# Hot-table split by tile parity, reordered bank turns, and a start-up table split shared between the scalar and vector engines

A Trainium2 kernel in raw Bass, reviewed for correctness before it was run.

## The reference

~~~python
import numpy as np
import jax
import jax.numpy as jnp
def _softmax(x, axis=-1):
    return jax.nn.softmax(x, axis=axis)
def _gelu(x):
    return jax.nn.gelu(x, approximate=True)
def _silu(x):
    return jax.nn.silu(x)
def _sigmoid(x):
    return jax.nn.sigmoid(x)
def _layernorm(x, axis=-1, eps=1e-05):
    m = jnp.mean(x, axis=axis, keepdims=True)
    v = jnp.var(x, axis=axis, keepdims=True)
    return (x - m) / jnp.sqrt(v + eps)
def _scatter_add(tgt, idx, src, axis=0):
    return tgt.at[idx].add(src)
def _segment_sum(src, seg, n):
    return jax.ops.segment_sum(src, seg, n)
kernel_name = 'mk_dlrm_tower_d1_rec_r8_815cc1'
def setup_inputs(seed: int=0):
    np.random.seed(seed)
    _w = jnp.asarray
    def _rec_inputs():
        import jax
        import jax.numpy as jnp
        _tk = jax.random.key(seed)
        ids = jnp.stack([jax.random.randint(jax.random.fold_in(_tk, 200 + f), (2048,), 0, v, jnp.int32) for f, v in enumerate([125000, 12500, 12500, 1250, 1250, 12500, 1250, 12500, 1000, 12500, 1250, 1250, 12500, 1250, 1000, 1250, 12500, 1000, 12500, 1250, 1250, 1000, 1000, 1250, 1000, 1250])], axis=1)
        tbl_0 = 0.05 * jax.random.normal(jax.random.fold_in(_tk, 500 + 0), (125000, 128), jnp.float32)
        tbl_1 = 0.05 * jax.random.normal(jax.random.fold_in(_tk, 500 + 1), (12500, 128), jnp.float32)
        tbl_2 = 0.05 * jax.random.normal(jax.random.fold_in(_tk, 500 + 2), (12500, 128), jnp.float32)
        tbl_3 = 0.05 * jax.random.normal(jax.random.fold_in(_tk, 500 + 3), (1250, 128), jnp.float32)
        tbl_4 = 0.05 * jax.random.normal(jax.random.fold_in(_tk, 500 + 4), (1250, 128), jnp.float32)
        tbl_5 = 0.05 * jax.random.normal(jax.random.fold_in(_tk, 500 + 5), (12500, 128), jnp.float32)
        tbl_6 = 0.05 * jax.random.normal(jax.random.fold_in(_tk, 500 + 6), (1250, 128), jnp.float32)
        tbl_7 = 0.05 * jax.random.normal(jax.random.fold_in(_tk, 500 + 7), (12500, 128), jnp.float32)
        tbl_8 = 0.05 * jax.random.normal(jax.random.fold_in(_tk, 500 + 8), (1000, 128), jnp.float32)
        tbl_9 = 0.05 * jax.random.normal(jax.random.fold_in(_tk, 500 + 9), (12500, 128), jnp.float32)
        tbl_10 = 0.05 * jax.random.normal(jax.random.fold_in(_tk, 500 + 10), (1250, 128), jnp.float32)
        tbl_11 = 0.05 * jax.random.normal(jax.random.fold_in(_tk, 500 + 11), (1250, 128), jnp.float32)
        tbl_12 = 0.05 * jax.random.normal(jax.random.fold_in(_tk, 500 + 12), (12500, 128), jnp.float32)
        tbl_13 = 0.05 * jax.random.normal(jax.random.fold_in(_tk, 500 + 13), (1250, 128), jnp.float32)
        tbl_14 = 0.05 * jax.random.normal(jax.random.fold_in(_tk, 500 + 14), (1000, 128), jnp.float32)
        tbl_15 = 0.05 * jax.random.normal(jax.random.fold_in(_tk, 500 + 15), (1250, 128), jnp.float32)
        tbl_16 = 0.05 * jax.random.normal(jax.random.fold_in(_tk, 500 + 16), (12500, 128), jnp.float32)
        tbl_17 = 0.05 * jax.random.normal(jax.random.fold_in(_tk, 500 + 17), (1000, 128), jnp.float32)
        tbl_18 = 0.05 * jax.random.normal(jax.random.fold_in(_tk, 500 + 18), (12500, 128), jnp.float32)
        tbl_19 = 0.05 * jax.random.normal(jax.random.fold_in(_tk, 500 + 19), (1250, 128), jnp.float32)
        tbl_20 = 0.05 * jax.random.normal(jax.random.fold_in(_tk, 500 + 20), (1250, 128), jnp.float32)
        tbl_21 = 0.05 * jax.random.normal(jax.random.fold_in(_tk, 500 + 21), (1000, 128), jnp.float32)
        tbl_22 = 0.05 * jax.random.normal(jax.random.fold_in(_tk, 500 + 22), (1000, 128), jnp.float32)
        tbl_23 = 0.05 * jax.random.normal(jax.random.fold_in(_tk, 500 + 23), (1250, 128), jnp.float32)
        tbl_24 = 0.05 * jax.random.normal(jax.random.fold_in(_tk, 500 + 24), (1000, 128), jnp.float32)
        tbl_25 = 0.05 * jax.random.normal(jax.random.fold_in(_tk, 500 + 25), (1250, 128), jnp.float32)
        _rk = jax.random.fold_in(_tk, 7)
        r_dense_features = -0.000520686 + 1.00062 * jax.random.normal(jax.random.fold_in(_rk, 101), (2048, 128), jnp.float32)
        W_top1 = 0.0405887 * jax.random.normal(jax.random.fold_in(_tk, 801), (607, 512), jnp.float32)
        W_top2 = 0.0441942 * jax.random.normal(jax.random.fold_in(_tk, 802), (512, 256), jnp.float32)
        W_top3 = 0.0625 * jax.random.normal(jax.random.fold_in(_tk, 803), (256, 1), jnp.float32)
        b_top1 = jnp.zeros((512,), jnp.float32)
        b_top2 = jnp.zeros((256,), jnp.float32)
        return (r_dense_features, ids, tbl_0, tbl_1, tbl_2, tbl_3, tbl_4, tbl_5, tbl_6, tbl_7, tbl_8, tbl_9, tbl_10, tbl_11, tbl_12, tbl_13, tbl_14, tbl_15, tbl_16, tbl_17, tbl_18, tbl_19, tbl_20, tbl_21, tbl_22, tbl_23, tbl_24, tbl_25, W_top1, b_top1, W_top2, b_top2, W_top3)
    r_dense_features, ids, tbl_0, tbl_1, tbl_2, tbl_3, tbl_4, tbl_5, tbl_6, tbl_7, tbl_8, tbl_9, tbl_10, tbl_11, tbl_12, tbl_13, tbl_14, tbl_15, tbl_16, tbl_17, tbl_18, tbl_19, tbl_20, tbl_21, tbl_22, tbl_23, tbl_24, tbl_25, W_top1, b_top1, W_top2, b_top2, W_top3 = _rec_inputs()
    def _L0_rec_setup():
        import jax, jax.numpy as jnp
        import numpy as np
        B, F, D = (2048, 26, 128)
        key = jax.random.key(seed)
        k1, k2 = jax.random.split(key)
        dense_features = jax.random.normal(k1, (B, D), dtype=jnp.float32)
        sparse_values = jax.random.normal(k2, (B, F, D), dtype=jnp.float32)
        return {'dense_features': dense_features, 'sparse_values': sparse_values}
    _L0_rec_all = _L0_rec_setup()
    _L0_rec_in = {k: v for k, v in _L0_rec_all.items() if k in ()}
    del _L0_rec_all
    return {'r_dense_features': r_dense_features, 'ids': ids, 'tbl_0': tbl_0, 'tbl_1': tbl_1, 'tbl_2': tbl_2, 'tbl_3': tbl_3, 'tbl_4': tbl_4, 'tbl_5': tbl_5, 'tbl_6': tbl_6, 'tbl_7': tbl_7, 'tbl_8': tbl_8, 'tbl_9': tbl_9, 'tbl_10': tbl_10, 'tbl_11': tbl_11, 'tbl_12': tbl_12, 'tbl_13': tbl_13, 'tbl_14': tbl_14, 'tbl_15': tbl_15, 'tbl_16': tbl_16, 'tbl_17': tbl_17, 'tbl_18': tbl_18, 'tbl_19': tbl_19, 'tbl_20': tbl_20, 'tbl_21': tbl_21, 'tbl_22': tbl_22, 'tbl_23': tbl_23, 'tbl_24': tbl_24, 'tbl_25': tbl_25, 'W_top1': W_top1, 'b_top1': b_top1, 'W_top2': W_top2, 'b_top2': b_top2, 'W_top3': W_top3}
def reference(r_dense_features, ids, tbl_0, tbl_1, tbl_2, tbl_3, tbl_4, tbl_5, tbl_6, tbl_7, tbl_8, tbl_9, tbl_10, tbl_11, tbl_12, tbl_13, tbl_14, tbl_15, tbl_16, tbl_17, tbl_18, tbl_19, tbl_20, tbl_21, tbl_22, tbl_23, tbl_24, tbl_25, W_top1, b_top1, W_top2, b_top2, W_top3):
    import jax
    import jax.numpy as jnp
    def _L0_rec_ref(dense_features, sparse_values):
        import jax, jax.numpy as jnp
        import numpy as np
        B, F, D = (2048, 26, 128)
        sd = jnp.einsum('bfd,bd->bf', sparse_values, dense_features)
        ss = jnp.einsum('bfd,bgd->bfg', sparse_values, sparse_values)
        iu, ju = jnp.triu_indices(F, k=1)
        pairs = ss[:, iu, ju]
        return jnp.concatenate([dense_features, sd, pairs], axis=1)
    e = jnp.stack([tbl_0[ids[:, 0]], tbl_1[ids[:, 1]], tbl_2[ids[:, 2]], tbl_3[ids[:, 3]], tbl_4[ids[:, 4]], tbl_5[ids[:, 5]], tbl_6[ids[:, 6]], tbl_7[ids[:, 7]], tbl_8[ids[:, 8]], tbl_9[ids[:, 9]], tbl_10[ids[:, 10]], tbl_11[ids[:, 11]], tbl_12[ids[:, 12]], tbl_13[ids[:, 13]], tbl_14[ids[:, 14]], tbl_15[ids[:, 15]], tbl_16[ids[:, 16]], tbl_17[ids[:, 17]], tbl_18[ids[:, 18]], tbl_19[ids[:, 19]], tbl_20[ids[:, 20]], tbl_21[ids[:, 21]], tbl_22[ids[:, 22]], tbl_23[ids[:, 23]], tbl_24[ids[:, 24]], tbl_25[ids[:, 25]]], axis=1)
    z = _L0_rec_ref(r_dense_features, e)
    z = z.reshape(z.shape[0], -1)
    h = jnp.concatenate([z, r_dense_features], axis=1)
    h = jnp.maximum(h @ W_top1 + b_top1, 0.0)
    h = jnp.maximum(h @ W_top2 + b_top2, 0.0)
    y = h @ W_top3
    return y
_drawn_inputs = setup_inputs
def setup_inputs(seed=0):
    import zlib
    import numpy as np
    out = dict(_drawn_inputs(seed))
    spreads = {'b_top1': (0.0, 0.1), 'b_top2': (0.0, 0.1)}
    factors = {}
    for name, (base, spread) in spreads.items():
        noise = np.random.default_rng([zlib.crc32(name.encode()), seed]).standard_normal(out[name].shape)
        drawn = base * np.exp(spread * noise) if base else spread * noise
        out[name] = jnp.asarray(drawn.astype(out[name].dtype))
    for name, factor in factors.items():
        out[name] = (out[name] * factor).astype(out[name].dtype)
    return out
~~~

## The kernel before

This version passed the check below.

~~~python
from contextlib import ExitStack
import numpy as np
import concourse.bass as bass
import concourse.mybir as mybir
P = 128
def build(nc, io):
    fp32, i32, bf16, fp16 = mybir.dt.float32, mybir.dt.int32, mybir.dt.bfloat16, mybir.dt.float16
    ALU = mybir.AluOpType
    ACT = mybir.ActivationFunctionType
    B, D = io["r_dense_features"].shape
    FIELDS = io["ids"].shape[1]
    N1, N2 = io["W_top2"].shape
    TILES = B // P
    NF = 1 + FIELDS
    PAD = 32
    PER = P // PAD
    PAIRS = NF * (NF - 1) // 2
    C1, C2 = N1 // P, N2 // P
    ZC = -(-PAIRS // P)
    zrows = [min(P, PAIRS - c * P) for c in range(ZC)]
    assert TILES % 2 == 0 and TILES >= 6 and D == P
    V, K = 1000, 125
    CH = V // K
    hot = [1 + i for i in range(FIELDS) if io[f"tbl_{i}"].shape[0] == V][-5:]
    HOT = len(hot)
    HA = 3
    hot_of = (hot[:HA], hot[HA:])
    H0, H1 = hot[0] - 1, hot[-1]
    cold = [f for f in range(NF) if f not in hot]
    groups = [cold[i:i + 4] for i in range(0, len(cold), 4)]
    assert len(groups) == 6 and HOT == 5 and V <= 2048
    TURNS = ((0, "onehot", 2, 4, "ids"), (1, "onehot", 3, 5, "ids"))
    BEFORE = 3
    AHEAD = {"onehot": 1, "ids": 2}
    def turn(b, t, what):
        at = TURNS[b].index(what)
        n = BEFORE + len(TURNS[b]) * t + at
        if isinstance(t, int):
            for s in range(max(0, t - 2), t + 1):
                for w in TURNS[b] if s < t else TURNS[b][:at]:
                    n -= w in AHEAD and s + AHEAD[w] >= TILES
        return n
    def ids_turn(b, t):
        return turn(b, t - 2, "ids") if not isinstance(t, int) or t > 1 else 2 * t
    def onehot_turn(b, t):
        return turn(b, t - 1, "onehot") if not isinstance(t, int) or t > 0 else 1
    pieces, at = [], 0
    for f in range(NF - 1):
        g = f + 1
        while g < NF:
            n = min(NF - g, P - at % P)
            pieces.append((f, g, n, at // P, at % P))
            at, g = at + n, g + n
    BY_POOL = 10
    HALF = 8
    HALVES = P // PER // HALF
    def progressions(fs):
        i = 0
        while i < len(fs):
            step = fs[i + 1] - fs[i] if i + 1 < len(fs) else 1
            n = 1
            while i + n < len(fs) and fs[i + n] - fs[i + n - 1] == step:
                n += 1
            yield i, fs[i], n, step
            i += n
    ctx = ExitStack()
    with ctx:
        def sb(name, shape, dt=fp32):
            return ctx.enter_context(nc.sbuf_tensor(name, shape, dt))
        def sem(name):
            return ctx.enter_context(nc.semaphore(name))
        ids = sb("ids_all", [P, TILES * FIELDS], i32)
        idx = [sb(f"idx{u}", [P, FIELDS], i32) for u in range(2)]
        ids16 = [sb(f"ids16_{u}", [P, H1 - H0], fp16) for u in range(2)]
        rows = [sb(f"rows{u}", [P, NF * D]) for u in range(2)]
        dense = sb("dense", [P, TILES * D])
        ident = sb("ident", [P, P])
        ident16 = sb("ident16", [P, P], fp16)
        table = sb("table", [K, HOT * CH * D])
        parts = [sb(f"table_part{i}", [K, HOT * CH * D], bf16) for i in range(3)]
        row_of = sb("row_of", [P, CH], i32)
        row_of_f = sb("row_of_f", [P, CH])
        idsb = sb("idsb", [P, HOT * P], fp16)
        onehot = sb("onehot", [K, CH * HOT * P], bf16)
        feats = [sb(f"feats{u}", [P, P * PAD]) for u in range(2)]
        denseT = [sb(f"denseT{u}", [P, P]) for u in range(2)]
        dots = [sb(f"dots{u}", [PAD, (NF - 1) * P]) for u in range(2)]
        z = [sb(f"z{u}", [P, ZC * P]) for u in range(2)]
        w1a = sb("w1a", [P, N1])
        w1b = sb("w1b", [P, N1])
        w1d = sb("w1d", [P, N1])
        w1z = sb("w1z", [P, ZC * N1])
        w2 = sb("w2", [P, C1 * N2])
        w3 = sb("w3", [P, C2])
        b1 = sb("b1", [P, C1])
        b2 = sb("b2", [P, C2])
        h1 = sb("h1", [P, C1 * P])
        h2 = sb("h2", [P, C2 * P])
        y = sb("y", [P, TILES])
        tp = [ctx.enter_context(nc.psum_tensor(f"tp{b}", [P, 512], fp32)) for b in range(2)]
        gp = [ctx.enter_context(nc.psum_tensor(f"gp{b}", [P, HALF * P], fp32)) for b in range(2)]
        h1p = ctx.enter_context(nc.psum_tensor("h1p", [P, C1 * P], fp32))
        h2p = ctx.enter_context(nc.psum_tensor("h2p", [P, 512], fp32))
        yp = h2p[:, C2 * P:C2 * P + TILES]
        ids_loaded = sem("ids_loaded")
        dense_loaded = sem("dense_loaded")
        table_loaded = [sem(f"table_loaded{s}") for s in range(HOT)]
        weights_loaded = sem("weights_loaded")
        row_of_ready = sem("row_of_ready")
        ident_ready = sem("ident_ready")
        setup_done = sem("setup_done")
        table_split = sem("table_split")
        w1d_ready = sem("w1d_ready")
        idx_staged = sem("idx_staged")
        dense_staged = sem("dense_staged")
        ids16_staged = sem("ids16_staged")
        tiles_begun = sem("tiles_begun")
        gathered = [[sem(f"gathered{u}_{i}") for i in range(len(groups))] for u in range(2)]
        tp_ready = [sem(f"tp_ready{b}") for b in range(2)]
        tp_copied = [sem(f"tp_copied{b}") for b in range(2)]
        onehot_ready = sem("onehot_ready")
        gram_ready = sem("gram_ready")
        gram_copied_dve = sem("gram_copied_dve")
        gram_copied_act = sem("gram_copied_act")
        packed = [sem(f"packed{u}") for u in range(2)]
        packed_by_pool = sem("packed_by_pool")
        h1_ready = sem("h1_ready")
        h1_relu = sem("h1_relu")
        h2_ready = sem("h2_ready")
        h2_relu = sem("h2_relu")
        y_ready = sem("y_ready")
        y_copied = sem("y_copied")
        stored = sem("stored")
        w1 = io["W_top1"]
        weight_loads = [
            (w1a[:, :], w1[0:D, :]),
            (w1b[:, :], w1[D + PAIRS:, :]),
            *[(w1z[0:n, c * N1:(c + 1) * N1], w1[D + c * P:D + c * P + n, :]) for c, n in enumerate(zrows)],
            (w2[:, :].rearrange("p (c n) -> p c n", c=C1), io["W_top2"].rearrange("(c p) n -> p c n", p=P)),
            (w3[:, :], io["W_top3"].rearrange("(c p) o -> p (c o)", p=P)),
            (b1[:, :], io["b_top1"].rearrange("(c p) -> p c", p=P)),
            (b2[:, :], io["b_top2"].rearrange("(c p) -> p c", p=P)),
        ]
        block = ctx.enter_context(nc.Block())
        def over_tiles(eng, tile, between=None):
            tile(0, 0, 0)
            tile(1, 0, 1)
            if between:
                between()
            with eng.Fori(1, TILES // 2 - 1) as k:
                tile(0, k, 2 * k)
                tile(1, k, 2 * k + 1)
            tile(0, TILES // 2 - 1, TILES - 2)
            tile(1, TILES // 2 - 1, TILES - 1)
        def there(t):
            return not isinstance(t, int) or 0 <= t < TILES
        def pack_piece(eng, u, piece, done):
            f, g, n, c, r0 = piece
            eng.dma_start(z[u][r0:r0 + n, c * P:(c + 1) * P], dots[u][g:g + n, f * P:(f + 1) * P]) \
               .then_inc(done, 16)
        @block.sync
        def _(sp):
            sp.dma_start(ids[:, :], io["ids"].rearrange("(p t) f -> p (t f)", p=P)).then_inc(ids_loaded, 16)
            for s, f in enumerate(hot):
                sp.dma_start(table[:, s * CH * D:(s + 1) * CH * D].rearrange("k (c d) -> k c d", c=CH),
                             io[f"tbl_{f - 1}"].rearrange("(c k) d -> k c d", k=K)).then_inc(table_loaded[s], 16)
                if s == 0:
                    sp.dma_start(dense[:, :], io["r_dense_features"].rearrange("(p t) d -> p (t d)", p=P)) \
                      .then_inc(dense_loaded, 16)
            def pack(u, k, t):
                sp.wait_ge(gram_copied_dve, HALVES * (t + 1) + 2)
                sp.wait_ge(gram_copied_act, HALVES * (t + 1) + 2)
                last = isinstance(t, int) and t == TILES - 1
                for piece in pieces[:-BY_POOL] if last else pieces:
                    pack_piece(sp, u, piece, packed[u])
            over_tiles(sp, pack)
            sp.wait_ge(y_copied, 1)
            sp.dma_start(io["out"].rearrange("(p t) o -> p (t o)", p=P), y[:, :]).then_inc(stored, 16)
            sp.wait_ge(stored, 16)
        @block.gpsimd
        def _(pool):
            def gather(u, k, t):
                pool.wait_ge(idx_staged, t + 1).then_inc(tiles_begun, 1)
                for i, group in enumerate(groups):
                    for f in group:
                        if f:
                            pool.indirect_dma_start(
                                rows[u][:, f * D:(f + 1) * D], None, io[f"tbl_{f - 1}"][:, :],
                                bass.IndirectOffsetOnAxis(idx[u][:, f - 1:f], 0)).then_inc(gathered[u][i], 16)
            pool.iota(row_of[:, :], [[K, CH]], base=0, channel_multiplier=1).then_inc(row_of_ready, 1)
            pool.memset(ident[:, :], 0.0).then_inc(ident_ready, 1)
            pool.wait_ge(ident_ready, 1)
            pool.affine_select(out=ident[:, :], in_=ident[:, :], compare_op=ALU.not_equal, fill=1.0, base=0,
                               pattern=[[-1, P]], channel_multiplier=1).then_inc(ident_ready, 1)
            over_tiles(pool, gather)
            pool.wait_ge(gram_copied_dve, HALVES * TILES + 2)
            pool.wait_ge(gram_copied_act, HALVES * TILES + 2)
            for piece in pieces[-BY_POOL:]:
                pack_piece(pool, 1, piece, packed_by_pool)
        def copy_gram(copy, u, h, js):
            dst = dots[u][:, :].rearrange("g (f c j) -> g c f j", f=NF - 1, j=PER)
            src = gp[h % 2][:, :].rearrange("p (c n) -> p c n", c=HALF)
            for j in js:
                last = copy(dst[0:NF, h * HALF:(h + 1) * HALF, :, j],
                            src[j * PAD:j * PAD + NF, :, j * (NF - 1):(j + 1) * (NF - 1)])
            return last
        def copy_features(copy, u, b, fs):
            src = tp[b][:, :].rearrange("d (f b) -> d f b", b=P)
            dst = feats[u][:, :].rearrange("d (b f) -> d f b", f=PAD)
            for at, f, n, step in progressions(fs):
                last = copy(dst[:, f:f + (n - 1) * step + 1:step, :], src[:, at:at + n, :])
            return last
        def copy_onehot_features(copy, eng, b, u, t):
            eng.wait_ge(tp_ready[b], onehot_turn(b, t) + 1)
            copy_features(copy, u, b, hot_of[b]).then_inc(tp_copied[b], 1)
        def copy_ids(copy, eng, b, t):
            eng.wait_ge(tp_ready[b], ids_turn(b, t) + 1)
            n = len(hot_of[b]) * P
            copy(idsb[:, b * HA * P:b * HA * P + n], tp[b][:, 0:n]).then_inc(tp_copied[b], 1)
        @block.vector
        def _(dve):
            copy = dve.tensor_copy
            def stage_rows(u, t):
                copy(idx[u][:, :], ids[:, bass.ds(t * FIELDS, FIELDS)]).then_inc(idx_staged, 1)
            def stage_dense(u, t):
                copy(rows[u][:, 0:D], dense[:, bass.ds(t * D, D)]).then_inc(dense_staged, 1)
            def stage_ids16(u, t):
                copy(ids16[u][:, :], ids[:, bass.ds(t * FIELDS + H0, H1 - H0)]).then_inc(ids16_staged, 1)
            def make_onehot(t):
                dve.wait_ge(tp_copied[0], ids_turn(0, t) + 2)
                dve.wait_ge(tp_copied[1], ids_turn(1, t) + 2)
                for c in range(CH):
                    last = dve.tensor_scalar(onehot[:, c * HOT * P:(c + 1) * HOT * P], idsb[0:K, :],
                                             row_of_f[0:K, c:c + 1], None, ALU.is_equal)
                last.then_inc(onehot_ready, 1)
            dve.sem_inc(tp_copied[0], 1)
            dve.sem_inc(gram_copied_dve, 2)
            dve.wait_ge(ids_loaded, 16)
            for u in range(2):
                stage_rows(u, u)
            for u in range(2):
                stage_ids16(u, u)
            for u in range(2):
                dve.memset(feats[u][:, :].rearrange("d (b f) -> d b f", f=PAD)[:, :, NF:], 0.0).then_inc(setup_done, 1)
            dve.wait_ge(ident_ready, 2)
            copy(ident16[:, :], ident[:, :]).then_inc(setup_done, 1)
            dve.wait_ge(row_of_ready, 1)
            copy(row_of_f[:, :], row_of[:, :]).then_inc(setup_done, 1)
            dve.wait_ge(setup_done, 4)
            dve.wait_ge(dense_loaded, 16)
            for u in range(2):
                stage_dense(u, u)
            copy_ids(copy, dve, 0, 0)
            make_onehot(0)
            hi, mid, lo = parts
            for s in range(HOT):
                cols = slice(s * CH * D, (s + 1) * CH * D)
                dve.wait_ge(table_loaded[s], 16)
                copy(hi[:, cols], table[:, cols]).then_inc(table_split, 1)
                dve.wait_ge(table_split, 4 * s + 1)
                dve.tensor_tensor(table[:, cols], table[:, cols], hi[:, cols], ALU.subtract).then_inc(table_split, 1)
                dve.wait_ge(table_split, 4 * s + 2)
                copy(mid[:, cols], table[:, cols]).then_inc(table_split, 1)
                dve.wait_ge(table_split, 4 * s + 3)
                dve.tensor_tensor(lo[:, cols], table[:, cols], mid[:, cols], ALU.subtract).then_inc(table_split, 1)
            copy_onehot_features(copy, dve, 0, 0, 0)
            copy_ids(copy, dve, 0, 1)
            make_onehot(1)
            dve.wait_ge(weights_loaded, 16 * len(weight_loads))
            dve.tensor_tensor(w1d[:, :], w1a[:, :], w1b[:, :], ALU.add).then_inc(w1d_ready, 1)
            def relu2(t):
                dve.wait_ge(h2_ready, t + 1)
                for c in range(C2):
                    dve.tensor_scalar(h2[:, c * P:(c + 1) * P], h2p[:, c * P:(c + 1) * P], b2[:, c:c + 1], 0.0,
                                      ALU.add, ALU.max).then_inc(h2_relu, 1)
            def tile(u, k, t):
                if there(t + 2):
                    stage_ids16(u, t + 2)
                def transposed(i):
                    dve.wait_ge(tp_ready[0], turn(0, t, i) + 1)
                    if i == 0:
                        copy(denseT[u][:, :], tp[0][:, 0:P])
                    copy_features(copy, u, 0, groups[i]).then_inc(tp_copied[0], 1)
                transposed(0)
                if there(t + 1):
                    copy_onehot_features(copy, dve, 0, 1 - u, t + 1)
                transposed(2)
                if there(t - 2):
                    relu2(t - 2)
                transposed(4)
                if there(t + 2):
                    copy_ids(copy, dve, 0, t + 2)
                for h in range(HALVES):
                    dve.wait_ge(gram_ready, HALVES * t + h + 1)
                    copy_gram(copy, u, h, (0, 1)).then_inc(gram_copied_dve, 1)
                    if h == 0 and there(t + 2):
                        stage_rows(u, t + 2)
                        stage_dense(u, t + 2)
                        make_onehot(t + 2)
            over_tiles(dve, tile)
            relu2(TILES - 2)
            relu2(TILES - 1)
            dve.wait_ge(y_ready, TILES)
            copy(y[:, :], yp).then_inc(y_copied, 1)
        @block.scalar
        def _(act):
            with nc.allow_non_contiguous_dma(reason="biases and W_top3: a few words per partition, once"):
                for dst, src in weight_loads:
                    act.dma_start(dst, src).then_inc(weights_loaded, 16)
            act.sem_inc(tp_copied[1], 1)
            act.sem_inc(gram_copied_act, 2)
            act.wait_ge(setup_done, 4)
            def copy(dst, src):
                return act.activation(dst, src, ACT.Copy)
            copy_ids(copy, act, 1, 0)
            copy_onehot_features(copy, act, 1, 0, 0)
            copy_ids(copy, act, 1, 1)
            def relu1(t):
                act.wait_ge(h1_ready, t + 1)
                for c in range(C1):
                    act.activation(h1[:, c * P:(c + 1) * P], h1p[:, c * P:(c + 1) * P], ACT.Relu,
                                   bias=b1[:, c:c + 1]).then_inc(h1_relu, 1)
            def tile(u, k, t):
                if there(t - 2):
                    relu1(t - 2)
                for what in TURNS[1]:
                    if what == "onehot":
                        if there(t + 1):
                            copy_onehot_features(copy, act, 1, 1 - u, t + 1)
                    elif what == "ids":
                        if there(t + 2):
                            copy_ids(copy, act, 1, t + 2)
                    else:
                        act.wait_ge(tp_ready[1], turn(1, t, what) + 1)
                        copy_features(copy, u, 1, groups[what]).then_inc(tp_copied[1], 1)
                for h in range(HALVES):
                    act.wait_ge(gram_ready, HALVES * t + h + 1)
                    copy_gram(copy, u, h, (2, 3)).then_inc(gram_copied_act, 1)
            def weights_here():
                act.wait_ge(weights_loaded, 16 * len(weight_loads))
            over_tiles(act, tile, weights_here)
            relu1(TILES - 2)
            relu1(TILES - 1)
        @block.tensor
        def _(pe):
            def broadcast_ids(u, t):
                pe.wait_ge(ids16_staged, t + 1)
                for b in range(2):
                    pe.wait_ge(tp_copied[b], ids_turn(b, t) + 1)
                    for s, f in enumerate(hot_of[b]):
                        n = f - 1 - H0
                        last = pe.matmul(tp[b][:, s * P:(s + 1) * P], ids16[u][:, n:n + 1].to_broadcast([P, P]),
                                         ident16[:, :], start=True, stop=True)
                    last.then_inc(tp_ready[b], 1)
            def onehot_products(t):
                pe.wait_ge(onehot_ready, t + 1)
                for b in range(2):
                    pe.wait_ge(tp_copied[b], onehot_turn(b, t) + 1)
                    for s in range(len(hot_of[b])):
                        for c in range(CH):
                            for i, part in enumerate(parts):
                                at = ((b * HA + s) * CH + c) * D
                                hots = (c * HOT + b * HA + s) * P
                                last = pe.matmul(tp[b][:, s * P:(s + 1) * P], part[:, at:at + D],
                                                 onehot[:, hots:hots + P], start=c == 0 and i == 0,
                                                 stop=c == CH - 1 and i == 2)
                    last.then_inc(tp_ready[b], 1)
            def transposes(u, k, t, i):
                b = 0 if i in TURNS[0] else 1
                if i == 0:
                    pe.wait_ge(dense_staged, t + 1)
                pe.wait_ge(gathered[u][i], 16 * sum(f > 0 for f in groups[i]) * (k + 1))
                pe.wait_ge(tp_copied[b], turn(b, t, i) + 1)
                for m, f in enumerate(groups[i]):
                    last = pe.transpose(tp[b][:, m * P:(m + 1) * P], rows[u][:, f * D:(f + 1) * D], ident[:, :])
                last.then_inc(tp_ready[b], 1)
            def gram(u, t):
                pe.wait_ge(tp_copied[0], turn(0, t, 4) + 2)
                pe.wait_ge(tp_copied[1], turn(1, t, 5) + 2)
                batch = feats[u][:, :].rearrange("d (b f) -> d b f", f=PAD)
                for h in range(HALVES):
                    pe.wait_ge(gram_copied_dve, HALVES * t + h + 1)
                    pe.wait_ge(gram_copied_act, HALVES * t + h + 1)
                    for c in range(HALF):
                        b = (h * HALF + c) * PER
                        last = pe.matmul(gp[h % 2][0:P - PAD + NF, c * P:c * P + PER * (NF - 1)],
                                         feats[u][:, b * PAD:(b + PER - 1) * PAD + NF], batch[:, b:b + PER, 0:NF - 1],
                                         start=True, stop=True)
                    last.then_inc(gram_ready, 1)
            def layer1(u, k):
                last = u == 1 and isinstance(k, int) and k == TILES // 2 - 1
                pe.wait_ge(packed[u], 16 * (len(pieces) * (k + 1) - (BY_POOL if last else 0)))
                if last:
                    pe.wait_ge(packed_by_pool, 16 * BY_POOL)
                for c in range(C1):
                    n = slice(c * P, (c + 1) * P)
                    pe.matmul(h1p[:, n], w1d[:, n], denseT[u][:, :], start=True, stop=False)
                    for q in range(ZC):
                        last = pe.matmul(h1p[:, n], w1z[0:zrows[q], q * N1 + c * P:q * N1 + (c + 1) * P],
                                         z[u][0:zrows[q], q * P:(q + 1) * P], start=False, stop=q == ZC - 1)
                last.then_inc(h1_ready, 1)
            def layer2(t):
                pe.wait_ge(h1_relu, C1 * (t + 1))
                for c in range(C2):
                    for q in range(C1):
                        last = pe.matmul(h2p[:, c * P:(c + 1) * P], w2[:, q * N2 + c * P:q * N2 + (c + 1) * P],
                                         h1[:, q * P:(q + 1) * P], start=q == 0, stop=q == C1 - 1)
                last.then_inc(h2_ready, 1)
            def layer3(t):
                pe.wait_ge(h2_relu, C2 * (t + 1))
                for c in range(C2):
                    last = pe.matmul(yp[:, bass.ds(t, 1)], h2[:, c * P:(c + 1) * P], w3[:, c:c + 1],
                                     start=c == 0, stop=c == C2 - 1)
                last.then_inc(y_ready, 1)
            pe.wait_ge(ident_ready, 2)
            pe.wait_ge(setup_done, 4)
            broadcast_ids(0, 0)
            pe.wait_ge(table_split, 4 * HOT)
            onehot_products(0)
            broadcast_ids(1, 1)
            def tile(u, k, t):
                behind = there(t - 2)
                if behind:
                    layer1(u, k - 1)
                transposes(u, k, t, 0)
                transposes(u, k, t, 1)
                if there(t + 1):
                    onehot_products(t + 1)
                transposes(u, k, t, 2)
                if behind:
                    layer2(t - 2)
                for i in (3, 4, 5):
                    transposes(u, k, t, i)
                if behind:
                    layer3(t - 2)
                if there(t + 2):
                    broadcast_ids(u, t + 2)
                gram(u, t)
            def weights_here():
                pe.wait_ge(w1d_ready, 1)
                pe.wait_ge(weights_loaded, 16 * len(weight_loads))
            over_tiles(pe, tile, weights_here)
            for u in range(2):
                layer1(u, TILES // 2 - 1)
                layer2(TILES - 2 + u)
                layer3(TILES - 2 + u)
def kernel(**inputs):
    import concourse.bacc as bacc
    from concourse.bass_utils import run_bass_kernel_spmd
    nc = bacc.Bacc("TRN2", target_bir_lowering=False, num_devices=1)
    arrays, io = {}, {}
    for name, a in inputs.items():
        a = np.ascontiguousarray(a)
        arrays["in_" + name] = a
        io[name] = nc.dram_tensor("in_" + name, a.shape, mybir.dt.from_np(a.dtype), kind="ExternalInput").ap()
    batch = inputs["ids"].shape[0]
    io["out"] = nc.dram_tensor("out_0", (batch, 1), mybir.dt.float32, kind="ExternalOutput").ap()
    build(nc, io)
    r = run_bass_kernel_spmd(nc, [arrays], core_ids=[0])
    return r.results[0]["out_0"]
~~~

## The change

The change rebalances the work on the five small tables served by one-hot matmuls. Even tiles use four of them and gather the fifth, and odd tiles use all five, so `hot_of` and `groups` now depend on tile parity. The one-hot and id-broadcast turns move earlier in each tile, with each PSUM bank handled separately, and one-hot construction is spread over the four Gram steps. At start-up the three-way bf16 split of the tables is pipelined between ScalarE (the casts) and VectorE (the subtractions), and the weight loads move to the sync queue and are awaited only after the first two tiles.

~~~diff
--- before.py
+++ after.py
@@ -22,15 +22,17 @@
     V, K = 1000, 125
     CH = V // K
     hot = [1 + i for i in range(FIELDS) if io[f"tbl_{i}"].shape[0] == V][-5:]
     HOT = len(hot)
-    HA = 3
-    hot_of = (hot[:HA], hot[HA:])
+    HA = 2
+    hot_of = [(hot[:HA], hot[HA:HOT - 1 + u]) for u in range(2)]
     H0, H1 = hot[0] - 1, hot[-1]
-    cold = [f for f in range(NF) if f not in hot]
-    groups = [cold[i:i + 4] for i in range(0, len(cold), 4)]
-    assert len(groups) == 6 and HOT == 5 and V <= 2048
-    TURNS = ((0, "onehot", 2, 4, "ids"), (1, "onehot", 3, 5, "ids"))
+    groups = []
+    for u in range(2):
+        cold = [f for f in range(NF) if f not in sum(hot_of[u], [])]
+        groups.append([cold[i:i + 4] for i in range(0, len(cold), 4)])
+    assert len(groups[0]) == len(groups[1]) == 6 and HOT == 5 and V <= 2048
+    TURNS = ((0, "onehot", "ids", 2, 4), ("onehot", "ids", 1, 3, 5))
     BEFORE = 3
     AHEAD = {"onehot": 1, "ids": 2}
     def turn(b, t, what):
         at = TURNS[b].index(what)
@@ -108,15 +110,16 @@
         weights_loaded = sem("weights_loaded")
         row_of_ready = sem("row_of_ready")
         ident_ready = sem("ident_ready")
         setup_done = sem("setup_done")
-        table_split = sem("table_split")
+        split = [sem(f"split{i}") for i in range(3)]
+        split_rest = sem("split_rest")
         w1d_ready = sem("w1d_ready")
         idx_staged = sem("idx_staged")
         dense_staged = sem("dense_staged")
         ids16_staged = sem("ids16_staged")
         tiles_begun = sem("tiles_begun")
-        gathered = [[sem(f"gathered{u}_{i}") for i in range(len(groups))] for u in range(2)]
+        gathered = [[sem(f"gathered{u}_{i}") for i in range(len(groups[u]))] for u in range(2)]
         tp_ready = [sem(f"tp_ready{b}") for b in range(2)]
         tp_copied = [sem(f"tp_copied{b}") for b in range(2)]
         onehot_ready = sem("onehot_ready")
         gram_ready = sem("gram_ready")
@@ -153,21 +156,26 @@
             tile(0, TILES // 2 - 1, TILES - 2)
             tile(1, TILES // 2 - 1, TILES - 1)
         def there(t):
             return not isinstance(t, int) or 0 <= t < TILES
+        def table_of(tensor, s):
+            return tensor[:, s * CH * D:(s + 1) * CH * D]
         def pack_piece(eng, u, piece, done):
             f, g, n, c, r0 = piece
             eng.dma_start(z[u][r0:r0 + n, c * P:(c + 1) * P], dots[u][g:g + n, f * P:(f + 1) * P]) \
                .then_inc(done, 16)
         @block.sync
         def _(sp):
             sp.dma_start(ids[:, :], io["ids"].rearrange("(p t) f -> p (t f)", p=P)).then_inc(ids_loaded, 16)
             for s, f in enumerate(hot):
-                sp.dma_start(table[:, s * CH * D:(s + 1) * CH * D].rearrange("k (c d) -> k c d", c=CH),
+                sp.dma_start(table_of(table, s).rearrange("k (c d) -> k c d", c=CH),
                              io[f"tbl_{f - 1}"].rearrange("(c k) d -> k c d", k=K)).then_inc(table_loaded[s], 16)
-                if s == 0:
+                if s == 2:
                     sp.dma_start(dense[:, :], io["r_dense_features"].rearrange("(p t) d -> p (t d)", p=P)) \
                       .then_inc(dense_loaded, 16)
+            with nc.allow_non_contiguous_dma(reason="biases and W_top3: a few words per partition, once"):
+                for dst, src in weight_loads:
+                    sp.dma_start(dst, src).then_inc(weights_loaded, 16)
             def pack(u, k, t):
                 sp.wait_ge(gram_copied_dve, HALVES * (t + 1) + 2)
                 sp.wait_ge(gram_copied_act, HALVES * (t + 1) + 2)
                 last = isinstance(t, int) and t == TILES - 1
@@ -180,9 +188,9 @@
         @block.gpsimd
         def _(pool):
             def gather(u, k, t):
                 pool.wait_ge(idx_staged, t + 1).then_inc(tiles_begun, 1)
-                for i, group in enumerate(groups):
+                for i, group in enumerate(groups[u]):
                     for f in group:
                         if f:
                             pool.indirect_dma_start(
                                 rows[u][:, f * D:(f + 1) * D], None, io[f"tbl_{f - 1}"][:, :],
@@ -211,12 +219,12 @@
                 last = copy(dst[:, f:f + (n - 1) * step + 1:step, :], src[:, at:at + n, :])
             return last
         def copy_onehot_features(copy, eng, b, u, t):
             eng.wait_ge(tp_ready[b], onehot_turn(b, t) + 1)
-            copy_features(copy, u, b, hot_of[b]).then_inc(tp_copied[b], 1)
-        def copy_ids(copy, eng, b, t):
+            copy_features(copy, u, b, hot_of[u][b]).then_inc(tp_copied[b], 1)
+        def copy_ids(copy, eng, b, u, t):
             eng.wait_ge(tp_ready[b], ids_turn(b, t) + 1)
-            n = len(hot_of[b]) * P
+            n = len(hot_of[u][b]) * P
             copy(idsb[:, b * HA * P:b * HA * P + n], tp[b][:, 0:n]).then_inc(tp_copied[b], 1)
         @block.vector
         def _(dve):
             copy = dve.tensor_copy
@@ -225,15 +233,18 @@
             def stage_dense(u, t):
                 copy(rows[u][:, 0:D], dense[:, bass.ds(t * D, D)]).then_inc(dense_staged, 1)
             def stage_ids16(u, t):
                 copy(ids16[u][:, :], ids[:, bass.ds(t * FIELDS + H0, H1 - H0)]).then_inc(ids16_staged, 1)
-            def make_onehot(t):
-                dve.wait_ge(tp_copied[0], ids_turn(0, t) + 2)
-                dve.wait_ge(tp_copied[1], ids_turn(1, t) + 2)
-                for c in range(CH):
-                    last = dve.tensor_scalar(onehot[:, c * HOT * P:(c + 1) * HOT * P], idsb[0:K, :],
+            def make_onehot(u, t, first, last):
+                if first == 0:
+                    dve.wait_ge(tp_copied[0], ids_turn(0, t) + 2)
+                    dve.wait_ge(tp_copied[1], ids_turn(1, t) + 2)
+                n = (HOT - 1 + u) * P
+                for c in range(first, last):
+                    made = dve.tensor_scalar(onehot[:, c * HOT * P:c * HOT * P + n], idsb[0:K, 0:n],
                                              row_of_f[0:K, c:c + 1], None, ALU.is_equal)
-                last.then_inc(onehot_ready, 1)
+                if last == CH:
+                    made.then_inc(onehot_ready, 1)
             dve.sem_inc(tp_copied[0], 1)
             dve.sem_inc(gram_copied_dve, 2)
             dve.wait_ge(ids_loaded, 16)
             for u in range(2):
@@ -246,29 +257,26 @@
             copy(ident16[:, :], ident[:, :]).then_inc(setup_done, 1)
             dve.wait_ge(row_of_ready, 1)
             copy(row_of_f[:, :], row_of[:, :]).then_inc(setup_done, 1)
             dve.wait_ge(setup_done, 4)
-            dve.wait_ge(dense_loaded, 16)
-            for u in range(2):
-                stage_dense(u, u)
-            copy_ids(copy, dve, 0, 0)
-            make_onehot(0)
-            hi, mid, lo = parts
-            for s in range(HOT):
-                cols = slice(s * CH * D, (s + 1) * CH * D)
-                dve.wait_ge(table_loaded[s], 16)
-                copy(hi[:, cols], table[:, cols]).then_inc(table_split, 1)
-                dve.wait_ge(table_split, 4 * s + 1)
-                dve.tensor_tensor(table[:, cols], table[:, cols], hi[:, cols], ALU.subtract).then_inc(table_split, 1)
-                dve.wait_ge(table_split, 4 * s + 2)
-                copy(mid[:, cols], table[:, cols]).then_inc(table_split, 1)
-                dve.wait_ge(table_split, 4 * s + 3)
-                dve.tensor_tensor(lo[:, cols], table[:, cols], mid[:, cols], ALU.subtract).then_inc(table_split, 1)
+            copy_ids(copy, dve, 0, 0, 0)
+            make_onehot(0, 0, 0, CH)
+            for s in range(HOT + 1):
+                if s < HOT:
+                    dve.wait_ge(split[0], s + 1)
+                    dve.tensor_tensor(table_of(table, s), table_of(table, s), table_of(parts[0], s), ALU.subtract) \
+                       .then_inc(split_rest, 1)
+                if s:
+                    dve.wait_ge(split[1], s)
+                    dve.tensor_tensor(table_of(parts[2], s - 1), table_of(table, s - 1), table_of(parts[1], s - 1),
+                                      ALU.subtract).then_inc(split[2], 1)
+                if s == 2:
+                    dve.wait_ge(dense_loaded, 16)
+                    for u in range(2):
+                        stage_dense(u, u)
             copy_onehot_features(copy, dve, 0, 0, 0)
-            copy_ids(copy, dve, 0, 1)
-            make_onehot(1)
-            dve.wait_ge(weights_loaded, 16 * len(weight_loads))
-            dve.tensor_tensor(w1d[:, :], w1a[:, :], w1b[:, :], ALU.add).then_inc(w1d_ready, 1)
+            copy_ids(copy, dve, 0, 1, 1)
+            make_onehot(1, 1, 0, CH)
             def relu2(t):
                 dve.wait_ge(h2_ready, t + 1)
                 for c in range(C2):
                     dve.tensor_scalar(h2[:, c * P:(c + 1) * P], h2p[:, c * P:(c + 1) * P], b2[:, c:c + 1], 0.0,
@@ -279,43 +287,51 @@
                 def transposed(i):
                     dve.wait_ge(tp_ready[0], turn(0, t, i) + 1)
                     if i == 0:
                         copy(denseT[u][:, :], tp[0][:, 0:P])
-                    copy_features(copy, u, 0, groups[i]).then_inc(tp_copied[0], 1)
+                    copy_features(copy, u, 0, groups[u][i]).then_inc(tp_copied[0], 1)
                 transposed(0)
                 if there(t + 1):
                     copy_onehot_features(copy, dve, 0, 1 - u, t + 1)
-                transposed(2)
                 if there(t - 2):
                     relu2(t - 2)
+                if there(t + 2):
+                    copy_ids(copy, dve, 0, u, t + 2)
+                transposed(2)
                 transposed(4)
-                if there(t + 2):
-                    copy_ids(copy, dve, 0, t + 2)
                 for h in range(HALVES):
                     dve.wait_ge(gram_ready, HALVES * t + h + 1)
                     copy_gram(copy, u, h, (0, 1)).then_inc(gram_copied_dve, 1)
                     if h == 0 and there(t + 2):
                         stage_rows(u, t + 2)
                         stage_dense(u, t + 2)
-                        make_onehot(t + 2)
-            over_tiles(dve, tile)
+                    if there(t + 2):
+                        make_onehot(u, t + 2, h * CH // HALVES, (h + 1) * CH // HALVES)
+            def weights_here():
+                dve.wait_ge(weights_loaded, 16 * len(weight_loads))
+                dve.tensor_tensor(w1d[:, :], w1a[:, :], w1b[:, :], ALU.add).then_inc(w1d_ready, 1)
+            over_tiles(dve, tile, weights_here)
             relu2(TILES - 2)
             relu2(TILES - 1)
             dve.wait_ge(y_ready, TILES)
             copy(y[:, :], yp).then_inc(y_copied, 1)
         @block.scalar
         def _(act):
-            with nc.allow_non_contiguous_dma(reason="biases and W_top3: a few words per partition, once"):
-                for dst, src in weight_loads:
-                    act.dma_start(dst, src).then_inc(weights_loaded, 16)
             act.sem_inc(tp_copied[1], 1)
             act.sem_inc(gram_copied_act, 2)
             act.wait_ge(setup_done, 4)
             def copy(dst, src):
                 return act.activation(dst, src, ACT.Copy)
-            copy_ids(copy, act, 1, 0)
+            copy_ids(copy, act, 1, 0, 0)
+            for s in range(HOT + 1):
+                if s < HOT:
+                    act.wait_ge(table_loaded[s], 16)
+                    copy(table_of(parts[0], s), table_of(table, s)).then_inc(split[0], 1)
+                if s:
+                    act.wait_ge(split_rest, s)
+                    copy(table_of(parts[1], s - 1), table_of(table, s - 1)).then_inc(split[1], 1)
             copy_onehot_features(copy, act, 1, 0, 0)
-            copy_ids(copy, act, 1, 1)
+            copy_ids(copy, act, 1, 1, 1)
             def relu1(t):
                 act.wait_ge(h1_ready, t + 1)
                 for c in range(C1):
                     act.activation(h1[:, c * P:(c + 1) * P], h1p[:, c * P:(c + 1) * P], ACT.Relu,
@@ -328,12 +344,12 @@
                         if there(t + 1):
                             copy_onehot_features(copy, act, 1, 1 - u, t + 1)
                     elif what == "ids":
                         if there(t + 2):
-                            copy_ids(copy, act, 1, t + 2)
+                            copy_ids(copy, act, 1, u, t + 2)
                     else:
                         act.wait_ge(tp_ready[1], turn(1, t, what) + 1)
-                        copy_features(copy, u, 1, groups[what]).then_inc(tp_copied[1], 1)
+                        copy_features(copy, u, 1, groups[u][what]).then_inc(tp_copied[1], 1)
                 for h in range(HALVES):
                     act.wait_ge(gram_ready, HALVES * t + h + 1)
                     copy_gram(copy, u, h, (2, 3)).then_inc(gram_copied_act, 1)
             def weights_here():
@@ -342,37 +358,35 @@
             relu1(TILES - 2)
             relu1(TILES - 1)
         @block.tensor
         def _(pe):
-            def broadcast_ids(u, t):
+            def broadcast_ids(b, u, t):
                 pe.wait_ge(ids16_staged, t + 1)
-                for b in range(2):
-                    pe.wait_ge(tp_copied[b], ids_turn(b, t) + 1)
-                    for s, f in enumerate(hot_of[b]):
-                        n = f - 1 - H0
-                        last = pe.matmul(tp[b][:, s * P:(s + 1) * P], ids16[u][:, n:n + 1].to_broadcast([P, P]),
-                                         ident16[:, :], start=True, stop=True)
-                    last.then_inc(tp_ready[b], 1)
-            def onehot_products(t):
+                pe.wait_ge(tp_copied[b], ids_turn(b, t) + 1)
+                for s, f in enumerate(hot_of[u][b]):
+                    n = f - 1 - H0
+                    last = pe.matmul(tp[b][:, s * P:(s + 1) * P], ids16[u][:, n:n + 1].to_broadcast([P, P]),
+                                     ident16[:, :], start=True, stop=True)
+                last.then_inc(tp_ready[b], 1)
+            def onehot_products(b, u, t):
                 pe.wait_ge(onehot_ready, t + 1)
-                for b in range(2):
-                    pe.wait_ge(tp_copied[b], onehot_turn(b, t) + 1)
-                    for s in range(len(hot_of[b])):
-                        for c in range(CH):
-                            for i, part in enumerate(parts):
-                                at = ((b * HA + s) * CH + c) * D
-                                hots = (c * HOT + b * HA + s) * P
-                                last = pe.matmul(tp[b][:, s * P:(s + 1) * P], part[:, at:at + D],
-                                                 onehot[:, hots:hots + P], start=c == 0 and i == 0,
-                                                 stop=c == CH - 1 and i == 2)
-                    last.then_inc(tp_ready[b], 1)
+                pe.wait_ge(tp_copied[b], onehot_turn(b, t) + 1)
+                for s in range(len(hot_of[u][b])):
+                    for c in range(CH):
+                        for i, part in enumerate(parts):
+                            at = ((b * HA + s) * CH + c) * D
+                            hots = (c * HOT + b * HA + s) * P
+                            last = pe.matmul(tp[b][:, s * P:(s + 1) * P], part[:, at:at + D],
+                                             onehot[:, hots:hots + P], start=c == 0 and i == 0,
+                                             stop=c == CH - 1 and i == 2)
+                last.then_inc(tp_ready[b], 1)
             def transposes(u, k, t, i):
-                b = 0 if i in TURNS[0] else 1
+                b = i % 2
                 if i == 0:
                     pe.wait_ge(dense_staged, t + 1)
-                pe.wait_ge(gathered[u][i], 16 * sum(f > 0 for f in groups[i]) * (k + 1))
+                pe.wait_ge(gathered[u][i], 16 * sum(f > 0 for f in groups[u][i]) * (k + 1))
                 pe.wait_ge(tp_copied[b], turn(b, t, i) + 1)
-                for m, f in enumerate(groups[i]):
+                for m, f in enumerate(groups[u][i]):
                     last = pe.transpose(tp[b][:, m * P:(m + 1) * P], rows[u][:, f * D:(f + 1) * D], ident[:, :])
                 last.then_inc(tp_ready[b], 1)
             def gram(u, t):
                 pe.wait_ge(tp_copied[0], turn(0, t, 4) + 2)
@@ -413,29 +427,34 @@
                                      start=c == 0, stop=c == C2 - 1)
                 last.then_inc(y_ready, 1)
             pe.wait_ge(ident_ready, 2)
             pe.wait_ge(setup_done, 4)
-            broadcast_ids(0, 0)
-            pe.wait_ge(table_split, 4 * HOT)
-            onehot_products(0)
-            broadcast_ids(1, 1)
+            for b in range(2):
+                broadcast_ids(b, 0, 0)
+            pe.wait_ge(split[2], HOT - 1)
+            for b in range(2):
+                onehot_products(b, 0, 0)
+            for b in range(2):
+                broadcast_ids(b, 1, 1)
+            pe.wait_ge(split[2], HOT)
             def tile(u, k, t):
                 behind = there(t - 2)
                 if behind:
                     layer1(u, k - 1)
                 transposes(u, k, t, 0)
-                transposes(u, k, t, 1)
                 if there(t + 1):
-                    onehot_products(t + 1)
-                transposes(u, k, t, 2)
+                    onehot_products(1, 1 - u, t + 1)
+                    onehot_products(0, 1 - u, t + 1)
+                if there(t + 2):
+                    broadcast_ids(1, u, t + 2)
                 if behind:
                     layer2(t - 2)
-                for i in (3, 4, 5):
+                if there(t + 2):
+                    broadcast_ids(0, u, t + 2)
+                for i in range(1, 6):
                     transposes(u, k, t, i)
                 if behind:
                     layer3(t - 2)
-                if there(t + 2):
-                    broadcast_ids(u, t + 2)
                 gram(u, t)
             def weights_here():
                 pe.wait_ge(w1d_ready, 1)
                 pe.wait_ge(weights_loaded, 16 * len(weight_loads))
~~~

## The check

The check is the build for the chip, then a run in the instruction-level simulator with its race detector on. The run must end, and the outputs must be finite and agree with the reference within bounds. The ways it can end:

A. it passes
B. a data race: two accesses to the same memory (SBUF, PSUM or DRAM) that nothing orders, a PSUM bank conflict among them
C. a semaphore race: a wait that different increments can meet, or an increment or clear that is not ordered with a wait and can change what the wait sees
D. deadlock or hang: instructions wait on each other for ever, whether the build finds the cycle, the simulator stops, or the run times out
E. NaN or inf turns up in an output or on the way
F. wrong values: finite, but they differ from the reference by more than the check allows
G. a read of memory that was never written or still holds another tile's data, or an access out of bounds
H. the build refuses the kernel: no space, an operand or instruction that the hardware rules do not allow, or a check of the builder such as low-precision accumulation
I. the chip stops the program with an error

## The review, before the run

**Bank turns (highest risk).** `TURNS` must match program order on the tensor engine and on each bank's copier.
- In a tile the tensor engine runs: transposes 0, one-hot bank 1, one-hot bank 0, ids bank 1, layer 2, ids bank 0, transposes 1 to 5.
- Bank 0 therefore sees 0, onehot, ids, 2, 4. Bank 1 sees onehot, ids, 1, 3, 5. Both equal `TURNS`.
- VectorE copies 0, onehot, (relu2), ids, 2, 4. ScalarE iterates `TURNS[1]` itself.
- The prologue uses turns 0, 1 and 2 on each bank, which matches `BEFORE = 3`.
- Tail of bank 0: tile 14 takes turns 73, 74, 75, 76 and tile 15 takes 77, 78, 79. Tail of bank 1: 73 to 76, then 77 to 79. No gap or repeat.

**Deadlock.**
- `relu2(t - 2)` precedes `copy_ids`, and both now come before `transposed(2)`. Layer 2 precedes `broadcast_ids(0, ...)` on the tensor engine, and that broadcast needs `stage_ids16` and the one-hot copy, both of which VectorE makes before relu2.
- Layer 2 needs relu1, the first thing ScalarE does in the tile after layer 1.
- One-hot products wait for `onehot_ready` at t+2, which VectorE supplies at the last Gram step of tile t-1.
- `ids16_staged` reaches t+3 at the top of VectorE's tile t, as `broadcast_ids(1, u, t + 2)` needs.

**Table split.**
- ScalarE: hi(s) after `table_loaded[s]`, then mid(s-1) after `split_rest >= s`.
- VectorE: residual after `split[0] >= s+1`, then lo(s-1) after `split[1] >= s`. The waits alternate without a cycle.
- VectorE's read of its own residual is ordered through `split_rest`, ScalarE and `split[1]`.
- `split[2] >= 4` covers slots 0 to 3, all that the even first tile uses. Slot 4 is first read after `pe.wait_ge(split[2], HOT)`.

**idsb and onehot, each a single buffer.** This place deserves the least trust, because the ids copy moved earlier and the readers are now in four chunks.
- ScalarE's `copy_ids` for t+2 waits on a broadcast the tensor engine issues after products for t+1. Those waited on `onehot_ready`, incremented only by the last chunk of `make_onehot(t+1)`. The old readers are done.
- `make_onehot(t+2)` overwrites `onehot` after VectorE has seen bank 0's products. Bank 1's were issued earlier on the same engine.
- Chunks are 0–2, 2–4, 4–6, 6–8, with one increment per tile.

**ids16, idx, rows, feats.**
- `stage_ids16(u, t+2)` follows `make_onehot` of tile t-2's work, which waited for both banks' ids copies.
- `idx` and `rows` are restaged after the first Gram result, hence after every transpose and gather wait.
- Each copier rewrites its part of `feats[1-u]` only after it has itself seen all four Gram steps of tile t-1.

**Parity and shapes.**
- Hot features are 15, 18, 22, 23, 25. Even tiles have 23 cold features and odd tiles 22, so six groups each.
- Gather, wait count, transpose and copy all use `groups[u]`. Feature 25 is gathered in even tiles.
- ids occupy 512 or 640 columns, and `make_onehot` uses `(HOT - 1 + u) * P`. The unwritten 128-column tail of an even tile is never read.
- Offsets `b * HA + s` agree between `idsb`, `onehot` and `parts`. Every call for t+1 passes `1 - u`.

**PSUM.** The layout is unchanged at eight banks. `layer3` still waits `h2_relu` before writing the bank shared with `h2p`. The two Gram copiers read partitions below 64 and from 64 upward, so different quadrants, which the Trainium skill's PSUM page allows.

**Weights.** Nine loads give 144 on `weights_loaded`. VectorE, ScalarE and the tensor engine all wait before the loop, and no weight or bias is used in tiles 0 and 1. `w1d_ready` comes from VectorE after tile 1, with no cycle.

**Dense staging.** Both increments now come inside the split loop, after `dense_loaded`. The tensor engine waits on `dense_staged`.

**Numerics.** In the table split only the engine doing the cast changes. The residuals absorb its rounding, and fp16 holds ids below 1000 exactly.

A 90%, B 3%, C 1%, D 2%, E 0.5%, F 1.5%, G 1%, H 0.7%, I 0.3%

Forecast: A.

## The result

The version passed the check.

## Why

The run shows one pass of the check. What follows is read from the code: no version with one of these lines left out was run.

**Bank turns.** The turn table must equal program order on three engines.
- In a tile the tensor engine serves bank 0 as 0, one-hot, ids, 2, 4 and bank 1 as one-hot, ids, 1, 3, 5. `TURNS` says the same.
- VectorE copies bank 0 in that order, and ScalarE walks `TURNS[1]` itself.
- For tile 0, bank 0 has turns 3, 4, 5, 6, 7 after prologue turns 0, 1 and 2.
- At the end, `turn` leaves out the ids turn of tile 14 and both look-ahead turns of tile 15. Both banks finish with turns 77, 78 and 79 and no gap.

One such slip would hang. Suppose VectorE had kept `copy_ids(copy, dve, 0, u, t + 2)` after `transposed(4)`. In tile 0, VectorE would stand at `transposed(2)`, ahead of its ids copy, waiting for `tp_ready[0]` to reach 7. The tensor engine, past both broadcasts and at transposes of group 2, would wait for `tp_copied[0]` to reach 7. The count would be 6: one initial increment plus turns 0 to 4 (not run).

**The single `onehot` and `idsb` buffers.**
- `make_onehot` waits for `ids_turn(0, t) + 2` and `ids_turn(1, t) + 2` when `first == 0`. On each bank the ids turn follows the one-hot turn, so both banks' old products are finished before the first chunk overwrites `onehot`. Later chunks follow on the same engine.
- ScalarE's next write to `idsb` waits for a broadcast issued after `onehot_products(1, 1 - u, t + 1)`. Those products waited for `onehot_ready`.
- `if last == CH` gives one increment per tile. An increment per chunk would let products start on a half-built matrix (not run).

**Parity.**
- `hot_of[0]` holds features 15, 18, 22 and 23, and `hot_of[1]` adds 25. Both parities have six cold groups, and gathers, wait counts, transposes and copies all use `groups[u]`.
- Work for t+1 passes `1 - u`. With `u` in `onehot_products`, odd tiles would make four products while the copier takes five, so feature 25 would be stale (not run).
- `n = (HOT - 1 + u) * P` keeps the first even tile off the last 128 columns of `idsb`, which are unwritten at that point.

**Start-up split.**
- The chain per table is `table_loaded[s]`, `split[0]`, `split_rest`, `split[1]`, `split[2]`. VectorE's read of its own residual is ordered through ScalarE's middle cast.
- ScalarE casts table s before it waits for residual s-1, and VectorE forms residual s before it waits for middle part s-1, so no cycle closes.
- `pe.wait_ge(split[2], HOT - 1)` is 4 and covers slots 0 to 3, all that tile 0 reads. A value of 3 would leave slot 3's middle and low parts unordered, since `onehot_ready` for tile 0 is raised before the split (not run).
- The later wait for `HOT` is probably redundant: VectorE builds tile 1's one-hot after the last `split[2]` increment.

**Late weights.** Nine loads make 144. All three users wait between tile 1 and tile 2, and layer 1 first runs in tile 2. `w1d_ready` needs the weight loads, which the sync engine issues before its first wait, and VectorE's tile 1, whose Gram products the tensor engine has already issued.

**Numerics.** `table - hi` and `residual - mid` use the casts actually stored, so ScalarE's rounding is carried into the next part.

The evidence does not settle which waits are strictly needed, nor the margin to the error bound.

## On a chip

The pass covers one simulated timing and the simulator's arithmetic; a chip run would still have to show ScalarE's fp32 to bf16 cast and the real DMA and engine timings under the new order. The two Gram copiers read one bank from different quadrants at once, which the Trainium skill's page "PSUM — Partial Sum Buffer" reports as clean on trn2. Nothing shown ran on a chip.

## The review in hindsight

The forecast of A was right. The deciding step was listing each bank's turns on the producing and the copying engine, comparing them with `TURNS`, and numbering the tail up to turn 79. The chain through `split` and `split_rest` closed another new risk.

One argument covered less than the code needs. For `onehot` the review says VectorE overwrites it "after VectorE has seen bank 0's products. Bank 1's were issued earlier on the same engine." That holds inside a tile, where bank 1 goes first. In the prologue the order is bank 0, then bank 1, so the argument, which the review made for `make_onehot(t+2)`, does not carry over to `make_onehot(1, 1, 0, CH)`. What covers both places is the pair of waits on `tp_copied[0]` and `tp_copied[1]` in `make_onehot`.

The line that onehot products wait on VectorE's "last Gram step of tile t-1" also leaves out tile 0, where the prologue's `make_onehot(1, 1, 0, CH)` supplies the count. Neither point changes the outcome.

## What to carry to other kernels

When turns on a shared PSUM bank are reordered, list the order on the producer and on every copier, compare both with the formula behind the waits, and number the prologue and the last trips separately. When buffer contents depend on parity, check that each call for a later tile passes that tile's parity and that every count uses the same list. When a write is cut into chunks, check that every chunk is ordered after the old readers of what it overwrites and that the new readers' wait cannot be met before the last chunk is written. The Trainium skill's page "VectorE: DVE Perf Modes" warns that a read after a write on that engine is not safe by program order alone, so find the semaphore chain even when it passes through another engine.
